# Whole two-layer recurrent kernel in raw Bass: per-engine streams in four-trip loops, hand-counted semaphores, shared SBUF buffers and eight PSUM banks

A Trainium2 kernel in raw Bass, reviewed for correctness before it was run.

## The reference

~~~python
import numpy as np
import jax
import jax.numpy as jnp
def _softmax(x, axis=-1):
    return jax.nn.softmax(x, axis=axis)
def _gelu(x):
    return jax.nn.gelu(x, approximate=True)
def _silu(x):
    return jax.nn.silu(x)
def _sigmoid(x):
    return jax.nn.sigmoid(x)
def _layernorm(x, axis=-1, eps=1e-05):
    m = jnp.mean(x, axis=axis, keepdims=True)
    v = jnp.var(x, axis=axis, keepdims=True)
    return (x - m) / jnp.sqrt(v + eps)
def _scatter_add(tgt, idx, src, axis=0):
    return tgt.at[idx].add(src)
def _segment_sum(src, seg, n):
    return jax.ops.segment_sum(src, seg, n)
kernel_name = 'mk_recurrent_d2_jaxref_r8_ffe168'
def setup_inputs(seed: int=0):
    np.random.seed(seed)
    _w = jnp.asarray
    def _L0_attn_setup():
        import jax, jax.numpy as jnp
        import numpy as np
        GAMMA = 0.96875
        H = 128
        B = 4
        L = 256
        key = jax.random.key(seed)
        k0, k1, k2, k3, k4 = jax.random.split(key, 5)
        x = jax.random.normal(k0, (B, L, H), dtype=jnp.float32)
        weight_q = jax.random.normal(k1, (H, H), dtype=jnp.float32) / H
        weight_k = jax.random.normal(k2, (H, H), dtype=jnp.float32) / H
        weight_v = jax.random.normal(k3, (H, H), dtype=jnp.float32) / H
        theta = jax.random.normal(k4, (H,), dtype=jnp.float32) / H
        return {'x': x, 'weight_q': weight_q, 'weight_k': weight_k, 'weight_v': weight_v, 'theta': theta}
    _L0_attn_in = _L0_attn_setup()
    def _L0_ffn_setup():
        import jax, jax.numpy as jnp
        import numpy as np
        D_IN, D_HID = (128, 512)
        def _ternary(key, shape):
            return jax.random.randint(key, shape, -1, 2).astype(jnp.float32)
        def _tlin(x, w, s):
            return jnp.einsum('bsi,oi->bso', x, w) * s
        key = jax.random.key(seed)
        ks = jax.random.split(key, 12)
        inv = lambda fan: 1.0 / np.sqrt(fan).astype(np.float32)
        return {'x': jax.random.normal(ks[0], (4, 256, D_IN), dtype=jnp.float32), 'w1_w': _ternary(ks[1], (D_HID, D_IN)), 'w1_s': jax.random.uniform(ks[2], (D_HID,), dtype=jnp.float32) * inv(D_IN), 'w2_w': _ternary(ks[3], (D_HID, D_IN)), 'w2_s': jax.random.uniform(ks[4], (D_HID,), dtype=jnp.float32) * inv(D_IN), 'h1_w': _ternary(ks[5], (D_HID, D_HID)), 'h1_s': jax.random.uniform(ks[6], (D_HID,), dtype=jnp.float32) * inv(D_HID), 'h2_w': _ternary(ks[7], (D_HID, D_HID)), 'h2_s': jax.random.uniform(ks[8], (D_HID,), dtype=jnp.float32) * inv(D_HID), 'w3_w': _ternary(ks[9], (D_IN, D_HID)), 'w3_s': jax.random.uniform(ks[10], (D_IN,), dtype=jnp.float32) * inv(D_HID)}
    _L0_ffn_in = _L0_ffn_setup()
    def _L1_attn_setup():
        import jax, jax.numpy as jnp
        import numpy as np
        from jax import lax
        B_, L_, D_, N_, K_ = (2, 512, 128, 16, 4)
        def silu(x):
            return x * jax.nn.sigmoid(x)
        def s6_forward(x, W_in, b_in, conv_w, conv_b, W_x, b_x, A_log, D_param, W_out, b_out):
            b, L, D = x.shape
            x_and_gate = x @ W_in + b_in
            x_ssm, gate = jnp.split(x_and_gate, 2, axis=-1)
            xc = jnp.transpose(x_ssm, (0, 2, 1))
            xc = lax.conv_general_dilated(xc, conv_w[:, None, :], window_strides=(1,), padding=[(K_ - 1, 0)], feature_group_count=D, dimension_numbers=('NCH', 'OIH', 'NCH')) + conv_b[None, :, None]
            x_conv = silu(jnp.transpose(xc, (0, 2, 1)))
            BC = x_conv @ W_x + b_x
            B_mat, C_mat = jnp.split(BC, 2, axis=-1)
            A_discrete = jnp.exp(-jnp.exp(A_log))
            def step(h, inp):
                xc_t, B_t, C_t = inp
                h = A_discrete[None] * h + xc_t[:, :, None] * B_t[:, None, :]
                y = jnp.einsum('bn,bdn->bd', C_t, h) + D_param * xc_t
                return (h, y)
            h0 = jnp.zeros((b, D, N_), x.dtype)
            xs = (jnp.transpose(x_conv, (1, 0, 2)), jnp.transpose(B_mat, (1, 0, 2)), jnp.transpose(C_mat, (1, 0, 2)))
            h_final, ys = lax.scan(step, h0, xs)
            y = jnp.transpose(ys, (1, 0, 2))
            y = y * silu(gate)
            y = y @ W_out + b_out
            final_state = h_final.mean(axis=1)
            return (y, final_state)
        def _reference_tuple_inner(x, W_in, b_in, conv_w, conv_b, W_x, b_x, A_log, D_param, W_out, b_out):
            return s6_forward(x, W_in, b_in, conv_w, conv_b, W_x, b_x, A_log, D_param, W_out, b_out)
        key = jax.random.key(seed)
        ks = jax.random.split(key, 11)
        s = lambda fan: 1.0 / np.sqrt(fan)
        return {'x': jax.random.normal(ks[0], (B_, L_, D_), jnp.float32), 'W_in': jax.random.normal(ks[1], (D_, 2 * D_), jnp.float32) * s(D_), 'b_in': jax.random.normal(ks[2], (2 * D_,), jnp.float32) * 0.01, 'conv_w': jax.random.normal(ks[3], (D_, K_), jnp.float32) * s(K_), 'conv_b': jax.random.normal(ks[4], (D_,), jnp.float32) * 0.01, 'W_x': jax.random.normal(ks[5], (D_, 2 * N_), jnp.float32) * s(D_), 'b_x': jax.random.normal(ks[6], (2 * N_,), jnp.float32) * 0.01, 'A_log': jax.random.normal(ks[7], (D_, N_), jnp.float32), 'D_param': jnp.ones((D_,), jnp.float32), 'W_out': jax.random.normal(ks[8], (D_, D_), jnp.float32) * s(D_), 'b_out': jax.random.normal(ks[9], (D_,), jnp.float32) * 0.01}
    _L1_attn_in = _L1_attn_setup()
    def _L1_ffn_setup():
        import jax, jax.numpy as jnp
        import numpy as np
        CAPACITY_FACTOR = 0.5
        key = jax.random.key(seed)
        ks = jax.random.split(key, 5)
        B, S, D, F = (4, 512, 128, 512)
        scale_in = 1.0 / np.sqrt(D)
        scale_ff = 1.0 / np.sqrt(F)
        return {'hidden_states': jax.random.normal(ks[0], (B, S, D), dtype=jnp.float32), 'w_router': jax.random.normal(ks[1], (D,), dtype=jnp.float32) * scale_in, 'W1': jax.random.normal(ks[2], (D, F), dtype=jnp.float32) * scale_in, 'b1': jnp.zeros((F,), dtype=jnp.float32), 'W2': jax.random.normal(ks[3], (F, D), dtype=jnp.float32) * scale_ff, 'b2': jnp.zeros((D,), dtype=jnp.float32)}
    _L1_ffn_in = _L1_ffn_setup()
    _d = {'L0_attn_x': _L0_attn_in['x'], 'L0_attn_weight_q': _L0_attn_in['weight_q'], 'L0_attn_weight_k': _L0_attn_in['weight_k'], 'L0_attn_weight_v': _L0_attn_in['weight_v'], 'L0_attn_theta': _L0_attn_in['theta'], 'L0_ffn_w1_w': _L0_ffn_in['w1_w'], 'L0_ffn_w1_s': _L0_ffn_in['w1_s'], 'L0_ffn_w2_w': _L0_ffn_in['w2_w'], 'L0_ffn_w2_s': _L0_ffn_in['w2_s'], 'L0_ffn_h1_w': _L0_ffn_in['h1_w'], 'L0_ffn_h1_s': _L0_ffn_in['h1_s'], 'L0_ffn_h2_w': _L0_ffn_in['h2_w'], 'L0_ffn_h2_s': _L0_ffn_in['h2_s'], 'L0_ffn_w3_w': _L0_ffn_in['w3_w'], 'L0_ffn_w3_s': _L0_ffn_in['w3_s'], 'L1_attn_W_in': _L1_attn_in['W_in'], 'L1_attn_b_in': _L1_attn_in['b_in'], 'L1_attn_conv_w': _L1_attn_in['conv_w'], 'L1_attn_conv_b': _L1_attn_in['conv_b'], 'L1_attn_W_x': _L1_attn_in['W_x'], 'L1_attn_b_x': _L1_attn_in['b_x'], 'L1_attn_A_log': _L1_attn_in['A_log'], 'L1_attn_D_param': _L1_attn_in['D_param'], 'L1_attn_W_out': _L1_attn_in['W_out'], 'L1_attn_b_out': _L1_attn_in['b_out'], 'L1_ffn_w_router': _L1_ffn_in['w_router'], 'L1_ffn_W1': _L1_ffn_in['W1'], 'L1_ffn_b1': _L1_ffn_in['b1'], 'L1_ffn_W2': _L1_ffn_in['W2'], 'L1_ffn_b2': _L1_ffn_in['b2']}
    _x0 = _d['L0_attn_x']
    _d['L0_attn_x'] = jax.random.normal(jax.random.fold_in(jax.random.key(seed), 1), (4, 1024, 128), dtype=_x0.dtype)
    del _x0
    return _d
def reference(L0_attn_x, L0_attn_weight_q, L0_attn_weight_k, L0_attn_weight_v, L0_attn_theta, L0_ffn_w1_w, L0_ffn_w1_s, L0_ffn_w2_w, L0_ffn_w2_s, L0_ffn_h1_w, L0_ffn_h1_s, L0_ffn_h2_w, L0_ffn_h2_s, L0_ffn_w3_w, L0_ffn_w3_s, L1_attn_W_in, L1_attn_b_in, L1_attn_conv_w, L1_attn_conv_b, L1_attn_W_x, L1_attn_b_x, L1_attn_A_log, L1_attn_D_param, L1_attn_W_out, L1_attn_b_out, L1_ffn_w_router, L1_ffn_W1, L1_ffn_b1, L1_ffn_W2, L1_ffn_b2):
    def _L0_attn_ref(x, weight_q, weight_k, weight_v, theta):
        import jax, jax.numpy as jnp
        import numpy as np
        GAMMA = 0.96875
        H = 128
        B = 4
        L = 256
        Bb, Ll, Hh = x.shape
        dt = x.dtype
        seq = jnp.arange(1, Ll + 1, dtype=dt)
        zero = jnp.asarray(0.0, dtype=dt)
        thetas = jnp.exp(zero * seq[:, None] * theta[None, :])
        theta_conj = thetas
        q = jnp.matmul(x, weight_q) * thetas[None]
        k = jnp.matmul(x, weight_k) * theta_conj[None]
        v = jnp.matmul(x, weight_v)
        n = jnp.arange(Ll)
        diff = n[:, None] - n[None, :]
        D = jnp.where(diff >= 0, jnp.asarray(GAMMA, dt) ** diff.astype(dt), jnp.zeros((), dt))
        scores = jnp.einsum('bid,bjd->bij', q, k) * D[None]
        return jnp.einsum('bij,bjd->bid', scores, v)
    def _L0_ffn_ref(x, w1_w, w1_s, w2_w, w2_s, h1_w, h1_s, h2_w, h2_s, w3_w, w3_s):
        import jax, jax.numpy as jnp
        import numpy as np
        D_IN, D_HID = (128, 512)
        def _ternary(key, shape):
            return jax.random.randint(key, shape, -1, 2).astype(jnp.float32)
        def _tlin(x, w, s):
            return jnp.einsum('bsi,oi->bso', x, w) * s
        h = jax.nn.silu(_tlin(x, w1_w, w1_s)) * _tlin(x, w2_w, w2_s)
        h = jax.nn.gelu(_tlin(h, h1_w, h1_s), approximate=False)
        h = jax.nn.gelu(_tlin(h, h2_w, h2_s), approximate=False)
        return _tlin(h, w3_w, w3_s)
    def _L1_attn_ref(x, W_in, b_in, conv_w, conv_b, W_x, b_x, A_log, D_param, W_out, b_out):
        import jax, jax.numpy as jnp
        import numpy as np
        from jax import lax
        B_, L_, D_, N_, K_ = (2, 512, 128, 16, 4)
        def silu(x):
            return x * jax.nn.sigmoid(x)
        def s6_forward(x, W_in, b_in, conv_w, conv_b, W_x, b_x, A_log, D_param, W_out, b_out):
            b, L, D = x.shape
            x_and_gate = x @ W_in + b_in
            x_ssm, gate = jnp.split(x_and_gate, 2, axis=-1)
            xc = jnp.transpose(x_ssm, (0, 2, 1))
            xc = lax.conv_general_dilated(xc, conv_w[:, None, :], window_strides=(1,), padding=[(K_ - 1, 0)], feature_group_count=D, dimension_numbers=('NCH', 'OIH', 'NCH')) + conv_b[None, :, None]
            x_conv = silu(jnp.transpose(xc, (0, 2, 1)))
            BC = x_conv @ W_x + b_x
            B_mat, C_mat = jnp.split(BC, 2, axis=-1)
            A_discrete = jnp.exp(-jnp.exp(A_log))
            def step(h, inp):
                xc_t, B_t, C_t = inp
                h = A_discrete[None] * h + xc_t[:, :, None] * B_t[:, None, :]
                y = jnp.einsum('bn,bdn->bd', C_t, h) + D_param * xc_t
                return (h, y)
            h0 = jnp.zeros((b, D, N_), x.dtype)
            xs = (jnp.transpose(x_conv, (1, 0, 2)), jnp.transpose(B_mat, (1, 0, 2)), jnp.transpose(C_mat, (1, 0, 2)))
            h_final, ys = lax.scan(step, h0, xs)
            y = jnp.transpose(ys, (1, 0, 2))
            y = y * silu(gate)
            y = y @ W_out + b_out
            final_state = h_final.mean(axis=1)
            return (y, final_state)
        def _reference_tuple_inner(x, W_in, b_in, conv_w, conv_b, W_x, b_x, A_log, D_param, W_out, b_out):
            return s6_forward(x, W_in, b_in, conv_w, conv_b, W_x, b_x, A_log, D_param, W_out, b_out)
        return _reference_tuple_inner(x, W_in, b_in, conv_w, conv_b, W_x, b_x, A_log, D_param, W_out, b_out)[0]
    def _L1_ffn_ref(hidden_states, w_router, W1, b1, W2, b2):
        import jax, jax.numpy as jnp
        import numpy as np
        CAPACITY_FACTOR = 0.5
        B, S, D = hidden_states.shape
        k = int(S * CAPACITY_FACTOR)
        scores = jnp.einsum('bsd,d->bs', hidden_states, w_router)
        top_scores, top_idx = jax.lax.top_k(scores, k)
        weights = jax.nn.sigmoid(top_scores)
        selected = jnp.take_along_axis(hidden_states, top_idx[:, :, None], axis=1)
        h = jax.nn.gelu(jnp.einsum('bkd,df->bkf', selected, W1) + b1)
        processed = jnp.einsum('bkf,fd->bkd', h, W2) + b2
        update = weights[:, :, None] * processed
        def scatter_one(xb, ib, ub):
            return xb.at[ib].add(ub)
        output = jax.vmap(scatter_one)(hidden_states, top_idx, update)
        return output
    x = L0_attn_x
    xn = _layernorm(x, axis=-1)
    s = _L0_attn_ref(xn, L0_attn_weight_q, L0_attn_weight_k, L0_attn_weight_v, L0_attn_theta)
    g = _silu(_L0_ffn_ref(xn, L0_ffn_w1_w, L0_ffn_w1_s, L0_ffn_w2_w, L0_ffn_w2_s, L0_ffn_h1_w, L0_ffn_h1_s, L0_ffn_h2_w, L0_ffn_h2_s, L0_ffn_w3_w, L0_ffn_w3_s))
    x = x + s * g
    xn = _layernorm(x, axis=-1)
    s = _L1_attn_ref(xn, L1_attn_W_in, L1_attn_b_in, L1_attn_conv_w, L1_attn_conv_b, L1_attn_W_x, L1_attn_b_x, L1_attn_A_log, L1_attn_D_param, L1_attn_W_out, L1_attn_b_out)
    g = _silu(_L1_ffn_ref(xn, L1_ffn_w_router, L1_ffn_W1, L1_ffn_b1, L1_ffn_W2, L1_ffn_b2))
    x = x + s * g
    return x
_drawn_inputs = setup_inputs
def setup_inputs(seed=0):
    import zlib
    import numpy as np
    out = dict(_drawn_inputs(seed))
    spreads = {'L1_attn_D_param': (1.0, 0.2), 'L1_ffn_b1': (0.0, 0.1), 'L1_ffn_b2': (0.0, 0.1)}
    factors = {}
    for name, (base, spread) in spreads.items():
        noise = np.random.default_rng([zlib.crc32(name.encode()), seed]).standard_normal(out[name].shape)
        drawn = base * np.exp(spread * noise) if base else spread * noise
        out[name] = jnp.asarray(drawn.astype(out[name].dtype))
    for name, factor in factors.items():
        out[name] = (out[name] * factor).astype(out[name].dtype)
    return out
~~~

## The kernel

A first version; none has passed the check yet.

The kernel computes both layers for four batch elements in one program. Layer 0 is chunked retention with a carried 128×128 state, gated by a ternary-weight MLP. Layer 1 is a conv plus S6 scan, gated by a top-half token-routed FFN. Each engine runs its own `Fori` over the batch. Apart from `ybank`, the PSUM hand-offs of a trip follow fixed job lists (`L0_ACT`, `L0_DVE`, `L1_ACT`, `L1_DVE`), so their wait values are the trip number times the list length plus a count taken from the job's index. Top-k is done by counting how many tokens beat each token, with a bf16 ones-matmul, and large buffers are aliased so that everything fits in SBUF.

~~~python
from contextlib import ExitStack
import numpy as np
import concourse.bass as bass
from concourse import mybir
F32 = mybir.dt.float32
BF16 = mybir.dt.bfloat16
ALU = mybir.AluOpType
ACT = mybir.ActivationFunctionType
P = 128
BATCH = 4
SEQ = 1024
HALF = 512
CH = SEQ // P
CPH = HALF // P
HID = 512
KT = HID // P
NSTATE = 16
DPG = P // NSTATE
NGRP = P // DPG
TAPS = 4
MEM_STEPS = CH - 3
TOPK = SEQ // 2
GAMMA = 0.96875
EPS = 1e-5
COLS = {}
_at = 0
for _name, _n in [("w1_s", KT), ("w2_s", KT), ("h1_s", KT), ("h2_s", KT), ("w3_s", 1), ("theta", 1),
                  ("b_in", 2), ("conv_w", TAPS), ("conv_b", 1), ("D", 1), ("b_out", 1), ("b1", KT),
                  ("b2", 1), ("b_x", 2), ("A_log", NGRP), ("gamma_col", 1)]:
    COLS[_name] = slice(_at, _at + _n)
    _at += _n
NCOLS = _at
L0_ACT = ([("xnT", g) for g in range(2)] + [("q", g) for g in range(2)]
          + [("z1", g, m) for g in range(2) for m in range(KT)] + [("u", g) for g in range(2)]
          + [("h1", g, m) for g in range(2) for m in range(KT)]
          + [("h2", g, m) for g in range(2) for m in range(KT)] + [("w3", g) for g in range(2)])
L0_DVE = ([(k, g) for g in range(2) for k in ("scores", "outer")]
          + [("z2", g, m) for g in range(2) for m in range(KT)] + [("s", g) for g in range(2)])
L1_ACT = ([(k, g) for k in ("xnT", "score", "ssm", "B", "C", "gate") for g in range(2)]
          + [("ffn", g, m) for g in range(2) for m in range(KT)])
L1_DVE = ([(k, g) for k in ("tok", "score_col", "rank", "ffn") for g in range(2)]
          + [("xs", gr, g) for gr in range(NGRP) for g in range(2)] + [("out", g) for g in range(2)])
def after(b, order, job):
    return b * len(order) + (order.index(job) + 1)
def before(b, order, job, banks):
    return b * len(order) + (order.index(job) + 1 - banks)
def program(nc, x_tok, x_feat, small, w_in0, h_w, w3T, retention_w, l1_w, w2_l1, decay_mask, gamma_row,
            identity, before_mask, spread, gather, out):
    with ExitStack() as ctx:
        def sb(name, shape, dt=F32):
            return ctx.enter_context(nc.sbuf_tensor(name, shape, dt))
        def ps(name, shape, dt=F32):
            return ctx.enter_context(nc.psum_tensor(name, shape, dt))
        def sem(name):
            return ctx.enter_context(nc.semaphore(name))
        col = sb("col", [P, NCOLS])
        w12T = sb("w12T", [P, 2, HID])
        hT = sb("hT", [P, 2, KT, HID])
        w3 = sb("w3", [P, KT, P])
        rw = sb("rw", [P, 3, P])
        lw = sb("lw", [P, 5 * P + P + HID])
        w2l = sb("w2l", [P, KT, P])
        mask = sb("mask", [P, P])
        grow = sb("grow", [P, P])
        ident = sb("ident", [P, P])
        tri = sb("tri", [P, P])
        spr = sb("spr", [P, NGRP, P])
        gat = sb("gat", [P, 2 * P - DPG])
        ones = sb("ones", [P, P], BF16)
        half_neg = sb("half_neg", [P, CH])
        wait_carrier = sb("wait_carrier", [P, 1])
        eps = sb("eps", [P, CH])
        theta1 = sb("theta1", [P, 1])
        wk_th = sb("wk_th", [P, P])
        qk = sb("qk", [P, P])
        aexp = sb("aexp", [P, NGRP])
        decay = sb("decay", [P, NGRP])
        W_IN, W_B, W_C, W_R, W_OUT, W_1 = (lw[:, 0:2 * P], lw[:, 2 * P:3 * P], lw[:, 3 * P:4 * P],
                                           lw[:, 4 * P:5 * P], lw[:, 5 * P:6 * P], lw[:, 6 * P:])
        xt = sb("xt", [P, CH, P])
        xf = sb("xf", [P, SEQ])
        st0 = sb("st0", [P, CH, 6])
        mv0 = sb("mv0", [P, CH, 2])
        ve0 = sb("ve0", [P, CH])
        rstd0 = sb("rstd0", [P, CH])
        xn = sb("xn", [P, CH, P])
        xg = sb("xg", [P, CH, P])
        xnT = sb("xnT", [P, SEQ])
        q = sb("q", [P, SEQ])
        qg = sb("qg", [P, SEQ])
        sc = sb("sc", [P, CH, P])
        mem = sb("mem", [P, CH, P])
        hid0 = sb("hid0", [P, 2, KT, HALF])
        hid1 = sb("hid1", [P, 2, KT, HALF])
        hb = [hid0, hid1, hid0]
        u = qg
        g0 = sb("g0", [P, SEQ])
        x1 = sb("x1", [P, SEQ])
        sg = x1
        st1 = sb("st1", [P, CH, 6])
        mv1 = sb("mv1", [P, CH, 2])
        ve1 = sb("ve1", [P, CH])
        rstd1 = sb("rstd1", [P, CH])
        yn = sb("yn", [P, CH, P])
        tie = yn
        ynT = sb("ynT", [P, SEQ])
        srow = sb("srow", [P, SEQ])
        scol = sb("scol", [P, CH])
        beats = sb("beats", [P, CH, SEQ], BF16)
        ssm = sb("ssm", [P, TAPS - 1 + SEQ])
        xc = sb("xc", [P, SEQ])
        Bt = sb("Bt", [P, SEQ])
        Ct = sb("Ct", [P, SEQ])
        gate = sb("gate", [P, SEQ])
        fh = sb("fh", [P, KT, HALF])
        g1 = sb("g1", [P, SEQ])
        sig = wgt = upd = mod = sigh = g1
        hs = sb("hs", [P, 2, SEQ])
        pr = sb("pr", [P, 2, SEQ])
        yg = sb("yg", [P, SEQ])
        yd = yg
        cv = [yg, xc]
        o = sb("o", [P, SEQ])
        t1 = o
        bank0a = [ps(f"bank0a{i}", [P, HALF]) for i in range(2)]
        bank0d = ps("bank0d", [P, HALF])
        bank1a = ps("bank1a", [P, HALF])
        bank1d = [ps(f"bank1d{i}", [P, HALF]) for i in range(2)]
        ybank = [ps(f"ybank{i}", [P, HALF]) for i in range(2)]
        params = sem("params")
        x_tok_in = sem("x_tok_in")
        x_feat_in = sem("x_feat_in")
        stored = sem("stored")
        consts_set = sem("consts_set")
        theta_ready = sem("theta_ready")
        wk_ready = sem("wk_ready")
        qk_full = sem("qk_full")
        qk_ready = sem("qk_ready")
        aexp_ready = sem("aexp_ready")
        decay_ready = sem("decay_ready")
        l0_act_full = sem("l0_act_full")
        l0_act_done = sem("l0_act_done")
        l0_dve_full = sem("l0_dve_full")
        l0_dve_done = sem("l0_dve_done")
        l1_act_full = sem("l1_act_full")
        l1_act_done = sem("l1_act_done")
        l1_dve_full = sem("l1_dve_full")
        l1_dve_done = sem("l1_dve_done")
        stats0 = sem("stats0")
        aggr0 = sem("aggr0")
        eps0 = sem("eps0")
        rstd0_ready = sem("rstd0_ready")
        xn_ready = sem("xn_ready")
        xg_ready = sem("xg_ready")
        qg_ready = sem("qg_ready")
        mem_step = sem("mem_step")
        x1_ready = sem("x1_ready")
        stats1 = sem("stats1")
        aggr1 = sem("aggr1")
        eps1 = sem("eps1")
        rstd1_ready = sem("rstd1_ready")
        tie_ready = sem("tie_ready")
        beats_ready = sem("beats_ready")
        sig_ready = sem("sig_ready")
        sigh_ready = sem("sigh_ready")
        conv_step = sem("conv_step")
        xc_ready = sem("xc_ready")
        upd_ready = sem("upd_ready")
        mod_ready = sem("mod_ready")
        g1_ready = sem("g1_ready")
        u_ready = sem("u_ready")
        p_ready = sem("p_ready")
        y_full = sem("y_full")
        yd_ready = sem("yd_ready")
        yg_ready = sem("yg_ready")
        o_ready = sem("o_ready")
        NPARAM = 12
        hs_ = lambda g: slice(g * HALF, (g + 1) * HALF)
        ck = lambda c: slice(c * P, (c + 1) * P)
        block = ctx.enter_context(nc.Block())
        @block.sync
        def _(sp):
            sp.dma_start(col[:], small).then_inc(params, 16)
            sp.dma_start(ident[:], identity).then_inc(params, 16)
            with sp.Fori(0, BATCH) as b:
                sp.wait_ge(xn_ready, b * 2)
                sp.dma_start(xt[:], x_tok[bass.ds(b, 1)].rearrange("o p c d -> (o p) c d")).then_inc(x_tok_in, 16)
                sp.wait_ge(x1_ready, b * 2)
                sp.dma_start(xf[:], x_feat[bass.ds(b, 1)].rearrange("o p t -> (o p) t")).then_inc(x_feat_in, 16)
                for g in range(2):
                    sp.wait_ge(o_ready, b * 2 + (g + 1))
                    sp.dma_start(out[bass.ds(b, 1), :, hs_(g)].rearrange("o p t -> (o p) t"), o[:, hs_(g)]).then_inc(stored, 16)
            sp.wait_ge(stored, BATCH * 2 * 16)
        @block.gpsimd
        def _(pool):
            pool.memset(ones[:], 1.0).then_inc(consts_set, 1)
            pool.memset(half_neg[:], -0.5).then_inc(consts_set, 1)
            pool.memset(eps[:], EPS).then_inc(consts_set, 1)
            pool.memset(mem[:, 0, :], 0.0).then_inc(consts_set, 1)
            pool.memset(ssm[:, 0:TAPS - 1], 0.0).then_inc(consts_set, 1)
            def rstd_l0(b):
                pool.wait_ge(aggr0, b + 1)
                pool.wait_ge(xn_ready, b * 2)
                pool.tensor_tensor(ve0[:], mv0[:, :, 1], eps[:], ALU.add).then_inc(eps0, 1)
                pool.wait_ge(eps0, b + 1)
                pool.tensor_tensor(rstd0[:], ve0[:], half_neg[:], ALU.pow).then_inc(rstd0_ready, 1)
            def scale_q(b):
                for g in range(2):
                    pool.wait_ge(l0_act_done, after(b, L0_ACT, ("q", g)))
                    v = lambda t: t[:, hs_(g)].rearrange("p (c i) -> p c i", i=P)
                    pool.tensor_tensor(v(qg), v(q), grow[:].rearrange("p (o i) -> p o i", o=1).broadcast_to([P, CPH, P]),
                                       ALU.mult).then_inc(qg_ready, 1)
            def rstd_l1(b):
                for g in range(2):
                    c = slice(g * CPH, (g + 1) * CPH)
                    pool.wait_ge(aggr1, b * 2 + (g + 1))
                    pool.tensor_tensor(ve1[:, c], mv1[:, c, 1], eps[:, c], ALU.add).then_inc(eps1, 1)
                    pool.wait_ge(eps1, b * 2 + (g + 1))
                    pool.tensor_tensor(rstd1[:, c], ve1[:, c], half_neg[:, c], ALU.pow).then_inc(rstd1_ready, 1)
            def weigh_states(b):
                pool.wait_ge(l1_act_done, after(b, L1_ACT, ("C", 1)))
                for gr in range(NGRP):
                    pool.wait_ge(l1_dve_done, after(b, L1_DVE, ("xs", gr, 1)))
                    if gr >= 2:
                        pool.wait_ge(y_full, b * NGRP + (gr - 1))
                    else:
                        pool.wait_ge(y_full, b * NGRP)
                    pool.tensor_tensor(pr[:, gr % 2, :], hs[:, gr % 2, :], Ct[:], ALU.mult).then_inc(p_ready, 1)
            pool.wait_ge(consts_set, 5)
            with pool.Fori(0, BATCH) as b:
                rstd_l0(b)
                scale_q(b)
                rstd_l1(b)
                weigh_states(b)
        @block.scalar
        def _(act):
            for dst, src in ((rw, retention_w), (w12T, w_in0), (mask, decay_mask), (grow, gamma_row), (hT, h_w),
                             (w3, w3T), (lw, l1_w), (spr, spread), (gat, gather), (tri, before_mask), (w2l, w2_l1)):
                if dst is not tri:
                    act.dma_start(dst[:], src).then_inc(params, 16)
                else:
                    act.dma_start(tri[:], src).then_inc(params, 16)
            act.wait_ge(params, 16 * (NPARAM + 1))
            act.activation(theta1[:], col[:, COLS["theta"]], ACT.Exp, scale=0.0).then_inc(theta_ready, 1)
            act.activation(aexp[:], col[:, COLS["A_log"]], ACT.Exp).then_inc(aexp_ready, 1)
            act.wait_ge(aexp_ready, 1)
            act.activation(decay[:], aexp[:], ACT.Exp, scale=-1.0).then_inc(decay_ready, 1)
            def take0(b, job, out_ap, func=ACT.Copy, **kw):
                act.wait_ge(l0_act_full, after(b, L0_ACT, job))
                act.activation(out_ap, bank0a[L0_ACT.index(job) % 2][:], func, **kw).then_inc(l0_act_done, 1)
            def take1(b, job, out_ap, func=ACT.Copy, **kw):
                act.wait_ge(l1_act_full, after(b, L1_ACT, job))
                act.activation(out_ap, bank1a[:], func, **kw).then_inc(l1_act_done, 1)
            def scale(name, m=0):
                s = COLS[name].start + m
                return col[:, s:s + 1]
            with act.Fori(0, BATCH) as b:
                for g in range(2):
                    take0(b, ("xnT", g), xnT[:, hs_(g)])
                for g in range(2):
                    act.wait_ge(qg_ready, b * 2)
                    take0(b, ("q", g), q[:, hs_(g)])
                for g in range(2):
                    for m in range(KT):
                        act.wait_ge(l0_dve_done, b * len(L0_DVE))
                        take0(b, ("z1", g, m), hid0[:, g, m, :], ACT.Silu, scale=scale("w1_s", m))
                for g in range(2):
                    take0(b, ("u", g), u[:, hs_(g)])
                for i, k in ((1, "h1"), (2, "h2")):
                    for g in range(2):
                        for m in range(KT):
                            take0(b, (k, g, m), hb[i][:, g, m, :], ACT.Gelu, scale=scale(k + "_s", m))
                for g in range(2):
                    act.wait_ge(x1_ready, b * 2)
                    take0(b, ("w3", g), g0[:, hs_(g)], ACT.Silu, scale=scale("w3_s"))
                for g in range(2):
                    act.wait_ge(mod_ready, b * 2)
                    take1(b, ("xnT", g), ynT[:, hs_(g)])
                for g in range(2):
                    act.wait_ge(beats_ready, b)
                    take1(b, ("score", g), srow[:, hs_(g)])
                for g in range(2):
                    act.wait_ge(conv_step, b * TAPS)
                    take1(b, ("ssm", g), ssm[:, TAPS - 1 + g * HALF:TAPS - 1 + (g + 1) * HALF], ACT.Identity,
                          bias=scale("b_in"))
                act.wait_ge(conv_step, b * TAPS + TAPS)
                act.wait_ge(yd_ready, b * 2)
                act.activation(xc[:], cv[(TAPS - 1) % 2][:], ACT.Silu, bias=scale("conv_b")).then_inc(xc_ready, 1)
                for g in range(2):
                    act.wait_ge(u_ready, b * 2 * NGRP)
                    take1(b, ("B", g), Bt[:, hs_(g)], ACT.Identity, bias=scale("b_x"))
                for g in range(2):
                    act.wait_ge(p_ready, b * NGRP)
                    take1(b, ("C", g), Ct[:, hs_(g)], ACT.Identity, bias=scale("b_x", 1))
                for g in range(2):
                    act.wait_ge(yg_ready, b * 2)
                    take1(b, ("gate", g), gate[:, hs_(g)], ACT.Silu, bias=scale("b_in", 1))
                act.wait_ge(o_ready, b * 2)
                act.activation(sig[:], srow[:], ACT.Tanh, scale=0.5).then_inc(sig_ready, 1)
                for g in range(2):
                    if g == 1:
                        act.wait_ge(l1_dve_full, after(b, L1_DVE, ("ffn", 0)))
                    for m in range(KT):
                        take1(b, ("ffn", g, m), fh[:, m, :], ACT.Gelu_apprx_tanh, bias=scale("b1", m))
                for g in range(2):
                    act.wait_ge(mod_ready, b * 2 + (g + 1))
                    act.wait_ge(o_ready, b * 2)
                    act.activation(g1[:, hs_(g)], mod[:, hs_(g)], ACT.Silu).then_inc(g1_ready, 1)
        @block.tensor
        def _(pe):
            def open0a(b, job):
                i = L0_ACT.index(job)
                if i >= 2:
                    pe.wait_ge(l0_act_done, b * len(L0_ACT) + (i - 1))
                else:
                    pe.wait_ge(l0_act_done, b * len(L0_ACT))
                return bank0a[i % 2]
            def open0d(b, job):
                pe.wait_ge(l0_dve_done, b * len(L0_DVE) + L0_DVE.index(job))
                return bank0d
            def open1a(b, job):
                pe.wait_ge(l1_act_done, b * len(L1_ACT) + L1_ACT.index(job))
                return bank1a
            def open1d(b, job):
                i = L1_DVE.index(job)
                if i >= 2:
                    pe.wait_ge(l1_dve_done, b * len(L1_DVE) + (i - 1))
                else:
                    pe.wait_ge(l1_dve_done, b * len(L1_DVE))
                return bank1d[i % 2]
            pe.wait_ge(wk_ready, 1)
            pe.matmul(bank0d[:, 0:P], rw[:, 0, :], wk_th[:], start=True, stop=True).then_inc(qk_full, 1)
            pe.wait_ge(qk_ready, 1)
            pe.wait_ge(consts_set, 5)
            with pe.Fori(0, BATCH) as b:
                for g in range(2):
                    pe.wait_ge(xn_ready, b * 2 + (g + 1))
                    bank = open0a(b, ("xnT", g))
                    for c in range(CPH):
                        last = pe.transpose(bank[:, ck(c)], xn[:, g * CPH + c, :], ident[:])
                    last.then_inc(l0_act_full, 1)
                for g in range(2):
                    bank = open0a(b, ("q", g))
                    pe.wait_ge(l0_act_done, after(b, L0_ACT, ("xnT", g)))
                    pe.matmul(bank[:], qk[:], xnT[:, hs_(g)], start=True, stop=True).then_inc(l0_act_full, 1)
                pe.wait_ge(xg_ready, b + 1)
                for g in range(2):
                    bank = open0d(b, ("scores", g))
                    pe.wait_ge(l0_act_done, after(b, L0_ACT, ("q", g)))
                    for c in range(g * CPH, (g + 1) * CPH):
                        last = pe.matmul(bank[:, ck(c - g * CPH)], xnT[:, ck(c)], q[:, ck(c)], start=True, stop=True)
                    last.then_inc(l0_dve_full, 1)
                    bank = open0d(b, ("outer", g))
                    for c in range(g * CPH, (g + 1) * CPH):
                        last = pe.matmul(bank[:, ck(c - g * CPH)], xg[:, c, :], xn[:, c, :], start=True, stop=True)
                    last.then_inc(l0_dve_full, 1)
                for g in range(2):
                    for m in range(KT):
                        bank = open0a(b, ("z1", g, m))
                        pe.matmul(bank[:], w12T[:, 0, ck(m)], xnT[:, hs_(g)], start=True, stop=True).then_inc(l0_act_full, 1)
                        bank = open0d(b, ("z2", g, m))
                        pe.matmul(bank[:], w12T[:, 1, ck(m)], xnT[:, hs_(g)], start=True, stop=True).then_inc(l0_dve_full, 1)
                for g in range(2):
                    bank = open0a(b, ("u", g))
                    pe.wait_ge(qg_ready, b * 2 + (g + 1))
                    for c in range(g * CPH, (g + 1) * CPH):
                        pe.matmul(bank[:, ck(c - g * CPH)], xn[:, c, :], sc[:, c, :], start=True, stop=False)
                        last = pe.matmul(bank[:, ck(c - g * CPH)], mem[:, c, :], qg[:, ck(c)], start=False, stop=True)
                    last.then_inc(l0_act_full, 1)
                for i, k in ((0, "h1"), (1, "h2")):
                    for g in range(2):
                        for m in range(KT):
                            bank = open0a(b, (k, g, m))
                            if i == 0:
                                pe.wait_ge(l0_dve_done, after(b, L0_DVE, ("z2", g, KT - 1)))
                            else:
                                pe.wait_ge(l0_act_done, after(b, L0_ACT, ("h1", g, KT - 1)))
                            for kt in range(KT):
                                last = pe.matmul(bank[:], hT[:, i, kt, ck(m)], hb[i][:, g, kt, :],
                                                 start=(kt == 0), stop=(kt == KT - 1))
                            last.then_inc(l0_act_full, 1)
                for g in range(2):
                    bank = open0a(b, ("w3", g))
                    pe.wait_ge(l0_act_done, after(b, L0_ACT, ("h2", g, KT - 1)))
                    for kt in range(KT):
                        last = pe.matmul(bank[:], w3[:, kt, :], hb[2][:, g, kt, :], start=(kt == 0), stop=(kt == KT - 1))
                    last.then_inc(l0_act_full, 1)
                for g in range(2):
                    bank = open0d(b, ("s", g))
                    pe.wait_ge(l0_act_done, after(b, L0_ACT, ("u", g)))
                    pe.matmul(bank[:], rw[:, 2, :], u[:, hs_(g)], start=True, stop=True).then_inc(l0_dve_full, 1)
                for g in range(2):
                    bank = open1d(b, ("tok", g))
                    pe.wait_ge(x1_ready, b * 2 + (g + 1))
                    for c in range(CPH):
                        last = pe.transpose(bank[:, ck(c)], x1[:, ck(g * CPH + c)], ident[:])
                    last.then_inc(l1_dve_full, 1)
                for g in range(2):
                    bank = open1a(b, ("xnT", g))
                    pe.wait_ge(l1_dve_done, after(b, L1_DVE, ("tok", g)))
                    for c in range(CPH):
                        last = pe.transpose(bank[:, ck(c)], yn[:, g * CPH + c, :], ident[:])
                    last.then_inc(l1_act_full, 1)
                def project(job, g, w):
                    bank = open1a(b, (job, g))
                    pe.wait_ge(l1_act_done, after(b, L1_ACT, ("xnT", g)))
                    pe.matmul(bank[:], w, ynT[:, hs_(g)], start=True, stop=True).then_inc(l1_act_full, 1)
                for g in range(2):
                    project("score", g, W_R)
                for g in range(2):
                    bank = open1d(b, ("score_col", g))
                    pe.wait_ge(l1_act_done, after(b, L1_ACT, ("score", g)))
                    for c in range(CPH):
                        last = pe.transpose(bank[:, ck(c)], srow[:, ck(g * CPH + c)], ident[:])
                    last.then_inc(l1_dve_full, 1)
                for g in range(2):
                    project("ssm", g, W_IN[:, 0:P])
                for job, w in (("B", W_B), ("C", W_C)):
                    for g in range(2):
                        bank = open1a(b, (job, g))
                        pe.wait_ge(xc_ready, b + 1)
                        pe.matmul(bank[:], w, xc[:, hs_(g)], start=True, stop=True).then_inc(l1_act_full, 1)
                for g in range(2):
                    project("gate", g, W_IN[:, P:2 * P])
                for g in range(2):
                    bank = open1d(b, ("rank", g))
                    pe.wait_ge(beats_ready, b + 1)
                    for c in range(CH):
                        last = pe.matmul(bank[:], ones[:], beats[:, c, hs_(g)], start=(c == 0), stop=(c == CH - 1))
                    last.then_inc(l1_dve_full, 1)
                for g in range(2):
                    for m in range(KT):
                        bank = open1a(b, ("ffn", g, m))
                        pe.matmul(bank[:], W_1[:, ck(m)], ynT[:, hs_(g)], start=True, stop=True).then_inc(l1_act_full, 1)
                    bank = open1d(b, ("ffn", g))
                    pe.wait_ge(l1_act_done, after(b, L1_ACT, ("ffn", g, KT - 1)))
                    for kt in range(KT):
                        last = pe.matmul(bank[:], w2l[:, kt, :], fh[:, kt, :], start=(kt == 0), stop=(kt == KT - 1))
                    last.then_inc(l1_dve_full, 1)
                def spread_x(gr):
                    for g in range(2):
                        bank = open1d(b, ("xs", gr, g))
                        pe.matmul(bank[:], spr[:, gr, :], xc[:, hs_(g)], start=True, stop=True).then_inc(l1_dve_full, 1)
                def gather_y(gr):
                    if gr == 0:
                        pe.wait_ge(yd_ready, b * 2)
                    pe.wait_ge(p_ready, b * NGRP + (gr + 1))
                    for g in range(2):
                        last = pe.matmul(ybank[g][:], gat[:, P - DPG * (gr + 1):2 * P - DPG * (gr + 1)], pr[:, gr % 2, hs_(g)],
                                         start=(gr == 0), stop=(gr == NGRP - 1))
                    last.then_inc(y_full, 1)
                spread_x(0)
                for gr in range(1, NGRP):
                    spread_x(gr)
                    gather_y(gr - 1)
                gather_y(NGRP - 1)
                for g in range(2):
                    bank = open1d(b, ("out", g))
                    pe.wait_ge(yg_ready, b * 2 + (g + 1))
                    pe.matmul(bank[:], W_OUT, yg[:, hs_(g)], start=True, stop=True).then_inc(l1_dve_full, 1)
        @block.vector
        def _(dve):
            dve.wait_ge(params, 16 * (NPARAM + 1))
            dve.wait_ge(theta_ready, 1)
            dve.tensor_scalar(wk_th[:], rw[:, 1, :], theta1[:, 0:1], theta1[:, 0:1], ALU.mult, ALU.mult).then_inc(wk_ready, 1)
            dve.wait_ge(qk_full, 1)
            dve.tensor_copy(qk[:], bank0d[:, 0:P]).then_inc(qk_ready, 1)
            dve.wait_ge(consts_set, 5)
            dve.wait_ge(decay_ready, 1)
            def scale(name, m=0):
                s = COLS[name].start + m
                return col[:, s:s + 1]
            def full0(b, job):
                dve.wait_ge(l0_dve_full, after(b, L0_DVE, job))
            def full1(b, job):
                dve.wait_ge(l1_dve_full, after(b, L1_DVE, job))
                return bank1d[L1_DVE.index(job) % 2]
            with dve.Fori(0, BATCH) as b:
                dve.wait_ge(x_tok_in, b * 16 + 16)
                for c in range(CH):
                    last = dve.bn_stats(st0[:, c, :], xt[:, c, :])
                last.then_inc(stats0, 1)
                dve.wait_ge(stats0, b + 1)
                dve.memset(wait_carrier[:], 0.0)
                for c in range(CH):
                    last = dve.bn_aggr(mv0[:, c, :], st0[:, c, :])
                last.then_inc(aggr0, 1)
                dve.wait_ge(rstd0_ready, b + 1)
                dve.wait_ge(aggr0, b + 1)
                for g in range(2):
                    for c in range(g * CPH, (g + 1) * CPH):
                        last = dve.tensor_scalar(xn[:, c, :], xt[:, c, :], mv0[:, c, 0:1], rstd0[:, c:c + 1],
                                                 ALU.subtract, ALU.mult)
                    last.then_inc(xn_ready, 1)
                dve.wait_ge(xn_ready, b * 2 + 2)
                dve.tensor_scalar(xg[:], xn[:], scale("gamma_col"), None, ALU.mult).then_inc(xg_ready, 1)
                for g in range(2):
                    cs = slice(g * CPH, (g + 1) * CPH)
                    full0(b, ("scores", g))
                    dve.tensor_tensor(sc[:, cs, :], bank0d[:].rearrange("p (c i) -> p c i", i=P),
                                      mask[:].rearrange("p (o i) -> p o i", o=1).broadcast_to([P, CPH, P]),
                                      ALU.mult).then_inc(l0_dve_done, 1)
                    full0(b, ("outer", g))
                    for c in range(g * CPH, (g + 1) * CPH):
                        if c == CPH:
                            dve.wait_ge(l0_dve_done, after(b, L0_DVE, ("outer", 0)))
                        elif c > 0:
                            dve.wait_ge(mem_step, b * MEM_STEPS + (c - g))
                        last = dve.scalar_tensor_tensor(mem[:, c + 1, :], mem[:, c, :], GAMMA ** P,
                                                        bank0d[:, ck(c - g * CPH)], ALU.mult, ALU.add)
                        if c + 1 in ((g + 1) * CPH, CH - 1):
                            last.then_inc(l0_dve_done, 1)
                            break
                        last.then_inc(mem_step, 1)
                for g in range(2):
                    for m in range(KT):
                        full0(b, ("z2", g, m))
                        dve.wait_ge(l0_act_done, after(b, L0_ACT, ("z1", g, m)))
                        dve.scalar_tensor_tensor(hb[0][:, g, m, :], bank0d[:], scale("w2_s", m), hid0[:, g, m, :],
                                                 ALU.mult, ALU.mult).then_inc(l0_dve_done, 1)
                for g in range(2):
                    full0(b, ("s", g))
                    dve.wait_ge(l0_act_done, after(b, L0_ACT, ("w3", g)))
                    dve.wait_ge(o_ready, b * 2)
                    dve.tensor_tensor(sg[:, hs_(g)], bank0d[:], g0[:, hs_(g)], ALU.mult).then_inc(l0_dve_done, 1)
                    dve.wait_ge(l0_dve_done, after(b, L0_DVE, ("s", g)))
                    dve.wait_ge(x_feat_in, b * 16 + 16)
                    dve.tensor_tensor(x1[:, hs_(g)], sg[:, hs_(g)], xf[:, hs_(g)], ALU.add).then_inc(x1_ready, 1)
                for g in range(2):
                    bank = full1(b, ("tok", g))
                    for c in range(g * CPH, (g + 1) * CPH):
                        last = dve.bn_stats(st1[:, c, :], bank[:, ck(c - g * CPH)])
                    last.then_inc(stats1, 1)
                    dve.wait_ge(stats1, b * 2 + (g + 1))
                    dve.memset(wait_carrier[:], 0.0)
                    for c in range(g * CPH, (g + 1) * CPH):
                        last = dve.bn_aggr(mv1[:, c, :], st1[:, c, :])
                    last.then_inc(aggr1, 1)
                for g in range(2):
                    bank = bank1d[L1_DVE.index(("tok", g)) % 2]
                    dve.wait_ge(rstd1_ready, b * 2 + (g + 1))
                    dve.wait_ge(aggr1, b * 2 + (g + 1))
                    for c in range(g * CPH, (g + 1) * CPH):
                        last = dve.tensor_scalar(yn[:, c, :], bank[:, ck(c - g * CPH)], mv1[:, c, 0:1],
                                                 rstd1[:, c:c + 1], ALU.subtract, ALU.mult)
                    last.then_inc(l1_dve_done, 1)
                for g in range(2):
                    bank = full1(b, ("score_col", g))
                    dve.tensor_copy(scol[:, g * CPH:(g + 1) * CPH],
                                    bank[:].rearrange("p (c i) -> p c i", i=P)[:, :, 0]).then_inc(l1_dve_done, 1)
                dve.wait_ge(l1_act_done, after(b, L1_ACT, ("ssm", 1)))
                dve.tensor_scalar(cv[0][:], ssm[:, 0:SEQ], scale("conv_w", 0), None, ALU.mult).then_inc(conv_step, 1)
                for k in range(1, TAPS):
                    dve.wait_ge(conv_step, b * TAPS + k)
                    dve.scalar_tensor_tensor(cv[k % 2][:], ssm[:, k:k + SEQ], scale("conv_w", k), cv[(k + 1) % 2][:],
                                             ALU.mult, ALU.add).then_inc(conv_step, 1)
                dve.wait_ge(l1_dve_done, after(b, L1_DVE, ("score_col", 1)))
                for c in range(CH):
                    dve.scalar_tensor_tensor(tie[:, c, :], srow[:, ck(c)], scol[:, c:c + 1], tri[:],
                                             ALU.is_equal, ALU.mult).then_inc(tie_ready, 1)
                for c in range(CH):
                    s_i = scol[:, c:c + 1]
                    if c > 0:
                        dve.tensor_scalar(beats[:, c, 0:c * P], srow[:, 0:c * P], s_i, None, ALU.is_lt)
                    if c < CH - 1:
                        dve.tensor_scalar(beats[:, c, (c + 1) * P:], srow[:, (c + 1) * P:], s_i, None, ALU.is_le)
                    dve.wait_ge(tie_ready, b * CH + (c + 1))
                    last = dve.scalar_tensor_tensor(beats[:, c, ck(c)], srow[:, ck(c)], s_i, tie[:, c, :],
                                                    ALU.is_lt, ALU.add)
                last.then_inc(beats_ready, 1)
                dve.wait_ge(sig_ready, b + 1)
                dve.tensor_scalar(sigh[:], sig[:], 0.5, 0.5, ALU.mult, ALU.add).then_inc(sigh_ready, 1)
                dve.wait_ge(sigh_ready, b + 1)
                for g in range(2):
                    bank = full1(b, ("rank", g))
                    dve.scalar_tensor_tensor(wgt[:, hs_(g)], bank[:], float(TOPK), sigh[:, hs_(g)],
                                             ALU.is_lt, ALU.mult).then_inc(l1_dve_done, 1)
                for g in range(2):
                    bank = full1(b, ("ffn", g))
                    dve.wait_ge(l1_dve_done, after(b, L1_DVE, ("rank", g)))
                    dve.scalar_tensor_tensor(upd[:, hs_(g)], bank[:], scale("b2"), wgt[:, hs_(g)],
                                             ALU.add, ALU.mult).then_inc(l1_dve_done, 1)
                for g in range(2):
                    dve.wait_ge(l1_dve_done, after(b, L1_DVE, ("ffn", g)))
                    dve.tensor_tensor(mod[:, hs_(g)], upd[:, hs_(g)], ynT[:, hs_(g)], ALU.add).then_inc(mod_ready, 1)
                dve.wait_ge(l1_act_done, after(b, L1_ACT, ("B", 1)))
                for gr in range(NGRP):
                    for g in range(2):
                        bank = full1(b, ("xs", gr, g))
                        dve.tensor_tensor(bank[:], bank[:], Bt[:, hs_(g)], ALU.mult).then_inc(u_ready, 1)
                    if gr >= 2:
                        dve.wait_ge(p_ready, b * NGRP + (gr - 1))
                    else:
                        dve.wait_ge(p_ready, b * NGRP)
                    for g in range(2):
                        bank = bank1d[L1_DVE.index(("xs", gr, g)) % 2]
                        dve.wait_ge(u_ready, b * 2 * NGRP + (2 * gr + g + 1))
                        h = hs[:, gr % 2, :]
                        if g == 1:
                            dve.wait_ge(l1_dve_done, after(b, L1_DVE, ("xs", gr, 0)))
                        dve.tensor_tensor_scan(h[:, hs_(g)], decay[:, gr:gr + 1].broadcast_to([P, HALF]), bank[:],
                                               0.0 if g == 0 else h[:, HALF - 1:HALF],
                                               ALU.mult, ALU.add).then_inc(l1_dve_done, 1)
                for g in range(2):
                    dve.wait_ge(y_full, b * NGRP + NGRP)
                    dve.scalar_tensor_tensor(yd[:, hs_(g)], xc[:, hs_(g)], scale("D"), ybank[g][:],
                                             ALU.mult, ALU.add).then_inc(yd_ready, 1)
                    dve.wait_ge(yd_ready, b * 2 + (g + 1))
                    dve.tensor_tensor(yg[:, hs_(g)], yd[:, hs_(g)], gate[:, hs_(g)], ALU.mult).then_inc(yg_ready, 1)
                for g in range(2):
                    bank = full1(b, ("out", g))
                    dve.wait_ge(g1_ready, b * 2 + (g + 1))
                    dve.wait_ge(stored, b * 32)
                    dve.scalar_tensor_tensor(t1[:, hs_(g)], bank[:], scale("b_out"), g1[:, hs_(g)],
                                             ALU.add, ALU.mult).then_inc(l1_dve_done, 1)
                    dve.wait_ge(l1_dve_done, after(b, L1_DVE, ("out", g)))
                    dve.tensor_tensor(o[:, hs_(g)], t1[:, hs_(g)], x1[:, hs_(g)], ALU.add).then_inc(o_ready, 1)
def constants():
    i = np.arange(P)
    diff = i[None, :] - i[:, None]
    decay_mask = np.where(diff >= 0, GAMMA ** np.maximum(diff, 0), 0.0)
    gamma_row = np.broadcast_to(GAMMA ** (i + 1.0), (P, P))
    before_mask = (i[:, None] < i[None, :]).astype(np.float32)
    n, dd = i // DPG, i % DPG
    spread = np.zeros((P, NGRP, P), np.float32)
    for g in range(NGRP):
        spread[DPG * g + dd, g, i] = 1.0
    gather = np.zeros((P, 2 * P - DPG), np.float32)
    gather[i, P - DPG + dd] = 1.0
    return {"decay_mask": decay_mask.astype(np.float32), "gamma_row": gamma_row.astype(np.float32),
            "identity": np.eye(P, dtype=np.float32), "before_mask": before_mask,
            "spread": spread, "gather": gather,
            "gamma_col": (GAMMA ** (P - 1.0 - i)).astype(np.float32)[:, None]}
def kernel(**inputs):
    import concourse.bacc as bacc
    from concourse.bass_utils import run_bass_kernel_spmd
    a = {k: np.asarray(v) for k, v in inputs.items()}
    c = constants()
    x = a["L0_attn_x"]
    def columns(v):
        return v.reshape(-1, P).T
    def k_tiles(w):
        return w.reshape(-1, P, w.shape[1]).transpose(1, 0, 2)
    a_log = a["L1_attn_A_log"].reshape(NGRP, DPG, NSTATE).transpose(2, 1, 0).reshape(P, NGRP)
    w_x, b_x = a["L1_attn_W_x"], a["L1_attn_b_x"]
    cols = {"w1_s": columns(a["L0_ffn_w1_s"]), "w2_s": columns(a["L0_ffn_w2_s"]), "h1_s": columns(a["L0_ffn_h1_s"]),
            "h2_s": columns(a["L0_ffn_h2_s"]), "w3_s": columns(a["L0_ffn_w3_s"]), "theta": columns(a["L0_attn_theta"]),
            "b_in": columns(a["L1_attn_b_in"]), "conv_w": a["L1_attn_conv_w"], "conv_b": columns(a["L1_attn_conv_b"]),
            "D": columns(a["L1_attn_D_param"]), "b_out": columns(a["L1_attn_b_out"]), "b1": columns(a["L1_ffn_b1"]),
            "b2": columns(a["L1_ffn_b2"]), "b_x": np.repeat(b_x, DPG).reshape(2, P).T, "A_log": a_log,
            "gamma_col": c.pop("gamma_col")}
    arrays = {
        "x_tok": x.reshape(BATCH, CH, P, P).transpose(0, 2, 1, 3),
        "x_feat": x.transpose(0, 2, 1),
        "small": np.concatenate([cols[k] for k in COLS], axis=1),
        "w_in0": np.stack([a["L0_ffn_w1_w"].T, a["L0_ffn_w2_w"].T], axis=1),
        "h_w": np.stack([k_tiles(a["L0_ffn_h1_w"].T), k_tiles(a["L0_ffn_h2_w"].T)], axis=1),
        "w3T": k_tiles(a["L0_ffn_w3_w"].T),
        "retention_w": np.stack([a["L0_attn_weight_q"].T, a["L0_attn_weight_k"].T, a["L0_attn_weight_v"]], axis=1),
        "l1_w": np.concatenate([a["L1_attn_W_in"], np.repeat(w_x, DPG, axis=1),
                                np.repeat(a["L1_ffn_w_router"][:, None], P, axis=1), a["L1_attn_W_out"],
                                a["L1_ffn_W1"]], axis=1),
        "w2_l1": k_tiles(a["L1_ffn_W2"]),
        **c,
    }
    nc = bacc.Bacc("TRN2", target_bir_lowering=False, num_devices=1)
    aps = {}
    for name, value in arrays.items():
        arrays[name] = np.ascontiguousarray(value)
        aps[name] = nc.dram_tensor(name, arrays[name].shape, mybir.dt.from_np(arrays[name].dtype),
                                   kind="ExternalInput").ap()
    out = nc.dram_tensor("out", (BATCH, P, SEQ), F32, kind="ExternalOutput").ap()
    program(nc, out=out, **aps)
    got = run_bass_kernel_spmd(nc, [arrays], core_ids=[0]).results[0]["out"]
    return np.ascontiguousarray(got.transpose(0, 2, 1))
~~~

## The check

The check is the build for the chip, then a run in the instruction-level simulator with its race detector on. The run must end, and the outputs must be finite and agree with the reference within bounds. The ways it can end:

A. it passes
B. a data race: two accesses to the same memory (SBUF, PSUM or DRAM) that nothing orders, a PSUM bank conflict among them
C. a semaphore race: a wait that different increments can meet, or an increment or clear that is not ordered with a wait and can change what the wait sees
D. deadlock or hang: instructions wait on each other for ever, whether the build finds the cycle, the simulator stops, or the run times out
E. NaN or inf turns up in an output or on the way
F. wrong values: finite, but they differ from the reference by more than the check allows
G. a read of memory that was never written or still holds another tile's data, or an access out of bounds
H. the build refuses the kernel: no space, an operand or instruction that the hardware rules do not allow, or a check of the builder such as low-precision accumulation
I. the chip stops the program with an error

## The review, before the run

**Space.** The SBUF tensors add up to 52,168 fp32 words, or 208,672 B per partition. The Trainium skill's SBUF page gives about 208 KiB (212,992 B) usable, so roughly 4 KiB is left for alignment. PSUM is 2+1+1+2+2 = 8 banks, exactly full. About 50 semaphores are used.

**Parameters.** SP issues 2 loads and ACT issues 11. The wait `16 * (NPARAM + 1)` is 208 = 13·16, so it needs every load. PE and Pool inherit this through `wk_ready` and `l0_act_done`.

**Job lists.** The lengths are 32, 14, 20 and 42. The two-bank lists are even, so bank parity survives the trip. PE, ACT and DVE all walk each list in list order.
- `l0_dve_done` gets 4+8+2 = 14 per trip.
- `l1_dve_done` gets 2+2+2+2+32+2 = 42 per trip.
- `open1d` for xs(gr+1, g) waits for exactly the count that scan(gr, g) produces.

**State chain.** `mem_step` rises at c = 0, 1, 2, 4, 5, which is 5 = `MEM_STEPS`. c = 3 and c = 6 increment `l0_dve_done` and break. c = 4 waits on ("outer", 0). PE reads `sc` and `mem` in "u" after the last z2 `open0d` has seen 11 DVE jobs, so all four scores/outer jobs are done.

**Aliases.**
- `u = qg`: ACT overwrites a half only after PE's "u" job on that half. Pool rewrites it after q of the next trip, which follows PE's "s".
- `hid0` as `hb[2]`: h2 writes come after every h1 matmul.
- `sg = x1`: the in-place add waits on ("s", g).
- `tie = yn`: DVE has already waited for ("ssm", 1), which follows the transposes of `yn`.
- `cv = [yg, xc]`: the previous trip's readers had finished once its "out" jobs were done. Each tap after the first waits on `conv_step`.
- The `g1` family: each step waits on the one before it (`sig_ready`, `sigh_ready`, rank, ffn, `mod_ready`, `g1_ready`). The next `sig` waits on `o_ready`.
- `t1 = o`: guarded by `stored >= b * 32`, which is both stores of every earlier trip. The current trip's first store can start only after that wait has passed once, so it cannot stand in for an older one.

**Scan pipeline.** `hs` slot reuse waits on `p_ready` gr-1, and `pr` slot reuse waits on `y_full` gr-1. `ybank` restarts only after `yd_ready` b*2. PE's order spread(gr), gather(gr-1) leaves no cycle. DVE reads `gate` after full1("ffn"), which transitively follows ACT's gate job.

**Same-engine reads after writes.** bn_stats/bn_aggr, xn/xg, scol/tie/beats, u/scan, the scan's initial value, yd/yg and t1/o each have a wait between them.

**Deadlock.** SP prefetch needs only earlier-trip counts. ACT's xc needs DVE's conv, which needs only ssm. `fh` reuse waits for ("ffn", 0). The trips close.

**Uninitialised reads.** `mem[:, 0]`, the three `ssm` pad columns, `ones` and `eps` are set under `consts_set` 5. Chunk 7 of the outer products is written but not needed.

**PSUM groups.** Each "u" chunk closes its two-matmul group before the next `start=True`. The long `ybank` accumulations have banks to themselves.

**Layouts.**
- `qk` = Wq·Wkᵀ, and the mask is [j, i].
- `gamma_col`·`gamma_row` gives exponent i+P−j.
- `spread`, `gather` and `A_log` agree on p = n·8+dd. The `gat` slice for gr = 0 ends at 248, its width.

**Numerics.** Tie-breaking is `is_le` for later chunks, `is_lt` for earlier ones, and equality times j<i on the diagonal. Counts up to 1023 are exact in fp32 PSUM. The typical score gap at the 512 cut is about 2e-3 against errors near 1e-6. GELU is exact in layer 0 and tanh-form in layer 1, as in the reference. Tanh(x/2)/2+1/2 is the sigmoid.

**Least trusted.** Pool's `tensor_tensor` with `ALU.pow` and the register-valued waits have to be accepted by the build. The narrow SBUF margin comes next. Nothing in the code shows either failing.

A 0.66, B 0.08, C 0.04, D 0.03, E 0.02, F 0.06, G 0.02, H 0.08, I 0.01

Forecast: A.

## The result

The version passed the check.

## Why

The run ended with no race, NaN or mismatch reported. No earlier try and no run with a part left out is shown, so each altered version below is read from the code and not run.

**Trips are nearly serial.** SP waits on `o_ready` at `b * 2 + (g + 1)` for both halves before its loop turns to load the next `xt`. DVE needs that load (`dve.wait_ge(x_tok_in, b * 16 + 16)`) to make `xn`. PE's batch work starts from `xn_ready` and ACT's work follows from there; Pool's starts from `aggr0`, which DVE raises after the same load. So the `o` results of trip b−1 precede the compute of trip b, and many cross-trip guards, such as `act.wait_ge(o_ready, b * 2)`, have this chain behind them. Moving the `xt` load ahead of the stores would remove SP's part of this chain and leave DVE's program order, which issues the `o` adds before the next trip's `xn`; the guards would then need checking again.

**Wait values.** The lists hold 32, 14, 20 and 42 jobs. Each consumer increments its done semaphore once per job and in list order, so `b * len(order)` is the count at the start of a trip. In the state chain, c = 0, 1, 2, 4 and 5 raise `mem_step`, which equals `MEM_STEPS = CH - 3`. c = 3 and c = 6 raise `l0_dve_done` instead. With `CH - 2`, the waits of the second trip would ask for a count one too high, and DVE would stop.

**Parameters.** There are thirteen loads and the wait is `16 * (NPARAM + 1)`, which is 208. Using `NPARAM` alone gives 192, which could be met with one load not yet complete.

**Stores share one semaphore.** The Trainium skill's DMA page warns that DMAs in flight on one semaphore can fill each other's counts. `dve.wait_ge(stored, b * 32)` equals the sum of every store issued before it first passes. A smaller value could be met while a store is still unfinished.

**Accumulation in "u".** Four chunks share one bank. The `sc` matmul has `start=True` and the `mem` matmul that follows it has `start=False`; the next chunk opens only afterwards. The skill's PSUM page says that a starting matmul clears the written bits of the whole bank on its quadrants. Issuing all four `sc` matmuls first would therefore make the earlier chunks' `mem` matmuls overwrite instead of add.

**Scan ring.** Scan gr waits for `p_ready` at gr−1, so Pool has finished with slot gr−2. Pool waits for `y_full` at gr−1, so PE has gathered slot gr−2. PE issues `spread_x(gr)` before `gather_y(gr - 1)`, so DVE is fed while Pool works. The second half's scan reads `h[:, HALF - 1:HALF]` only after the wait on `("xs", gr, 0)`.

**Aliases.** `mod`, `upd`, `wgt`, `sigh` and `sig` are all `g1`, and each step waits on the one before. `sg` is `x1`, and the add waits on `("s", g)`. `u` is `qg`: ACT writes a half only after PE's "u" matmuls on that half.

**Numbers.** `gamma_row` times `gamma_col` gives exponent i + P − j. `mem[:, 0, :]` is zeroed once and only slots 1 to 7 are written, so each batch element starts from zero state. Ranking compares copies of one `srow`. It uses `is_lt` for earlier chunks, `is_le` for later ones and `tri` on the diagonal, so the lower index wins a tie.

**Not settled.** The evidence does not show how near any score lies to the cut, how close the error came to its bound, or how much SBUF was left. Nor does it show whether the `wait_carrier` memsets are needed.

## On a chip

The skill's ScalarE pages say activations are table fits with per-function error budgets, so the exact agreement of Exp, Silu, Gelu and Tanh on silicon is still open. Whether rounding there could move a token across the top-512 cut, and how Pool's `ALU.pow` rounds, rests on nothing shown. The compute operands all start at partition 0, so by the code the mixed-quadrant VectorE hang on the skill's VectorE page does not apply.

## The review in hindsight

The forecast was right. The deciding step was counting with real numbers: list lengths of 32, 14, 20 and 42, `mem_step` rising five times, 13 loads against 208, and the check that `open1d` for the next group "waits for exactly the count that scan(gr, g) produces". Its SBUF sum of 52,168 words also holds.

One loose phrase is "SP prefetch needs only earlier-trip counts". The counts are as stated, but SP prefetches nothing across trips. In its loop the wait `o_ready, b * 2 + (g + 1)` and both stores come before the next trip's `xt` load. Reading the SP stream in order would have shown that trips are nearly serial, which closes most cross-trip hazards with one argument; the review defended them one by one.

It gave "errors near 1e-6" for the scores without deriving it, and it did not mention the `wait_carrier` memsets. Its least-trusted place, `ALU.pow` on Pool and the register-valued waits, was accepted by the build. None of this changed the outcome.

## What to carry to other kernels

In a hand-synchronised loop, first look for the chains that tie the end of a trip to the start of the next; they help show which cross-trip guards carry weight, and those guards must be checked again if a load is moved earlier. Then count increments per trip against the multiplier in every wait, including jobs that break out of a loop early. Where several DMAs share a semaphore, check that no wait can be met while a DMA that it counts is still unfinished, with a later one standing in for it. Where several accumulation groups share a PSUM bank and quadrant, check that each group ends before the next `start=True` matmul there.
